# A change to a kernel

A Trainium2 kernel in Tile. Each change is traced through the code before it is run; then its result is given, and at the end why.

## The inputs

From the reference program:

~~~python
kernel_name = 'mk_recurrent_d2_jaxref_r4_2f8faf'
~~~

The reference program's inputs, by name, type and shape:

~~~text
L0_attn_x: float32 [2, 2048, 256]
L0_attn_qkv_w: float32 [256, 768]
L0_attn_qkv_b: float32 [768]
L0_attn_rq_w: float32 [256, 64]
L0_attn_rq_b: float32 [64]
L0_attn_rkv_w: float32 [256, 128]
L0_attn_rkv_b: float32 [128]
L0_attn_rout_w: float32 [64, 256]
L0_attn_rout_b: float32 [256]
L0_attn_out_w: float32 [256, 256]
L0_attn_out_b: float32 [256]
L0_attn_gl_w: float32 [16, 1]
L0_attn_gr_w: float32 [16, 1]
L0_ffn_Wr: float32 [8, 256]
L0_ffn_W1: float32 [8, 256, 1024]
L0_ffn_b1: float32 [8, 1024]
L0_ffn_Wo: float32 [1024, 256]
L0_ffn_bo: float32 [256]
L0_ffn_gamma: float32 [256]
L0_ffn_beta: float32 [256]
L1_attn_ln1_g: float32 [256]
L1_attn_ln1_b: float32 [256]
L1_attn_w_qkv: float32 [256, 768]
L1_attn_b_qkv: float32 [768]
L1_attn_w_out: float32 [256, 256]
L1_attn_b_out: float32 [256]
L1_attn_ln2_g: float32 [256]
L1_attn_ln2_b: float32 [256]
L1_attn_w1: float32 [256, 1024]
L1_attn_b1: float32 [1024]
L1_attn_w2: float32 [1024, 256]
L1_attn_b2: float32 [256]
L1_ffn_wqkv: float32 [2, 256, 1536]
L1_ffn_q_scale: float32 [2, 64]
L1_ffn_k_scale: float32 [2, 64]
L1_ffn_wo: float32 [2, 512, 256]
L1_ffn_ln_g: float32 [2, 256]
L1_ffn_ln_b: float32 [2, 256]
L1_ffn_w1: float32 [2, 256, 1364]
L1_ffn_b1: float32 [2, 1364]
L1_ffn_w2: float32 [2, 682, 256]
L1_ffn_b2: float32 [2, 256]
~~~

## The kernel

This version passes the check below. Parts that the changes do not touch are left out, as marked.

~~~python
from contextlib import ExitStack
import concourse.bass as bass
import concourse.tile as tile
from concourse import mybir
from concourse._compat import with_exitstack
F32 = mybir.dt.float32
AF = mybir.ActivationFunctionType
ALU = mybir.AluOpType
AX = mybir.AxisListType
P = 128
B, S, D = 2, 2048, 256
NT = B * S // P
TPB = S // P
GT = 4
GW = GT * P
NG = NT // GT
GPB = NG // B
E, FF = 8, 1024
I32 = mybir.dt.int32
FT = NT + E - 1
DH, INNER, HID = 64, 512, 682
HC = 6
BIG = 1e30
CAP = 1e29
@with_exitstack
def kernel_body(ctx: ExitStack, tc: tile.TileContext, io: dict, col: dict):
# ... lines 27 to 29 left out
    def sb(pool, shape, tag, bufs=None):
        kw = {} if bufs is None else {"bufs": bufs}
        return pool.tile(list(shape), F32, name=tag, tag=tag, **kw)
    const = ctx.enter_context(tc.tile_pool(name="const", bufs=1, side="left"))
    ps = ctx.enter_context(tc.tile_pool(name="ps", bufs=2, space=PS))
    def bank(tag):
        return ps.tile([P, 512], F32, name=tag, tag=tag, bufs=4 if tag == "s" else 2)
    cst = sb(const, [P, io["cst"].shape[1]], "cst")
    nc.sync.dma_start(cst, io["cst"])
    ident = cst[:, 0:128]
    mask_c, mask_d = cst[:, 128:256], cst[:, 256:448]
    cols = sb(const, io["cols"].shape, "cols")
    nc.sync.dma_start(cols, io["cols"])
    nhalf = sb(const, [P, 16], "nhalf")
    nc.vector.memset(nhalf, -0.5)
    def cc(name, i=0, p=P):
        return cols[0:p, col[name] + i : col[name] + i + 1]
# ... lines 47 to 51 left out
    ati = const.tile([P, NT], I32, name="ati", tag="ati")
    def copy(i, out, in_):
        if i % 2:
            nc.scalar.copy(out, in_)
        else:
            nc.vector.tensor_copy(out, in_)
    def bc(ap, axis, shape):
        return ap.unsqueeze(axis).to_broadcast(list(shape))
    def ln_moments(pool, mv, i, pieces):
        st = sb(pool, [P, 2, 6], "ln_st", 2)
        for j, piece in enumerate(pieces):
            nc.vector.bn_stats(st[:, j, :], piece)
        nc.vector.bn_aggr(mv[:, i, :], st[:, 0 : len(pieces), :].rearrange("p a b -> p (a b)"))
    def ln_rsqrt(rs, mv, eps):
        n = mv.shape[1]
        nc.gpsimd.tensor_scalar(rs, mv[:, :, 1], eps, 1.0, ALU.add, ALU.mult)
        nc.gpsimd.tensor_tensor(rs, rs, nhalf[:, 0:n], ALU.pow)
    def normalize(out, in_, mv, rs, i):
        nc.vector.tensor_scalar(out, in_, mv[:, i, 0:1], rs[:, i : i + 1], ALU.subtract, ALU.mult)
    def in_turn(*lanes):
        order = []
        for i, (a, b, lane) in enumerate(lanes):
            total, at = sum(w for w, _ in lane), 0.0
            for w, do in lane:
                order.append((a + (b - a) * (at + w / 2) / total, i, len(order), do))
                at += w
        for _, _, _, do in sorted(order, key=lambda x: x[:3]):
# ... lines 79 to 89 stand in the diff
                    rhs=kT[32 * s : 32 * s + 32, v, k0 : k0 + 64 * nk],
# ... lines 91 to 100 stand in the diff
                    sc[:, 192 * v : 192 * v + 64 * nk].rearrange("p (k j) -> p k j", j=64),
                    mask[:, mask.shape[1] - 64 * nk :].rearrange("p (k j) -> p k j", j=64),
                    mn[:, v : v + 1],
                )
            for v in range(2):
                w = pr[:, :, v, :]
                nc.scalar.activation(
                    w, w, AF.Exp, bias=mn[:, v : v + 1], scale=-1.0, accum_out=zs[:, v, blk, s : s + 1]
                )
            prs.append(pr)
        return prs
    copies = [0]
    def turned(pool, prs):
        pts = []
        for pr in prs:
            nk = pr.shape[1]
            tp = bank("tp")
            for k in range(nk):
                nc.tensor.transpose(
                    tp[:, k * P : (k + 1) * P], pr[:, k, :, :].rearrange("p v j -> p (v j)"), ident
                )
            pt = sb(pool, [P, nk, P], "pt", 4)
            copies[0] += 1
# ... lines 124 to 133 stand in the diff
                        rhs=pt[64 * v : 64 * v + 64, k, :],
                        start=(k == 0),
                        stop=(k == nk - 1),
                    )
    def sums():
        return [bank("acc").rearrange("p (b q) -> p b q", q=P) for _ in range(2)]
    def sums_out(pool, acc):
        aT = sb(pool, [P, 2, 2, P], "aT", 2)
        for v in range(2):
            copy(v, aT[:, v, :, :], acc[v][:, 0:2, :])
        return aT
    def divided(pool, aT, rz):
        tp = bank("tp").rearrange("p (v b n) -> p v b n", v=2, b=2)
# ... lines 147 to 150 left out
        for e in range(2):
            h = slice(64 * e, 64 * e + 64)
            nc.vector.tensor_tensor(
# ... lines 154 to 156 left out
                ALU.mult,
            )
        return o
    def project_q(hT, w, q, bq, c):
        mm = bank("s")
        for k in range(2):
            nc.tensor.matmul(mm, lhsT=w[:, k, c * P : (c + 1) * P], rhs=hT[:, k, :], start=(k == 0), stop=(k == 1))
        m3 = mm.rearrange("p (b q) -> p b q", q=64)
        be, bo = bq
        nc.scalar.activation(q[:, c, :, 0, :], m3, AF.Identity, bias=be[:, c : c + 1], scale=cc("even"))
        nc.vector.tensor_scalar(q[:, c, :, 1, :], m3, cc("odd"), bo[:, c : c + 1], ALU.mult, ALU.add)
    def project_k(hT, w, kT, bk, c):
        mm = bank("s")
# ... lines 170 to 173 left out
        if c:
            nc.scalar.activation(kT[:, c, P:], mm, AF.Identity, bias=cc(bk, c))
# ... lines 176 to 178 left out
        mm = bank("s")[:, 0 : 2 * P].rearrange("p (b n) -> p b n", b=2)
# ... lines 180 to 193 left out
        be = sb(pool, [P, 2], "bqe", 1)
        bo = sb(pool, [P, 2], "bqo", 1)
        b = cols[:, col[name] : col[name] + 2]
        nc.vector.tensor_scalar(be, b, cc("even"), None, ALU.mult)
        nc.vector.tensor_scalar(bo, b, cc("odd"), None, ALU.mult)
# ... lines 199 to 207 left out
        mm = bank("s")[:, 0:D]
# ... lines 209 to 224 left out
    wq = ctx.enter_context(tc.tile_pool(name="wq", bufs=1, side="left"))
    ph = ctx.enter_context(tc.tile_pool(name="ph", bufs=1, side="left"))
# ... lines 227 to 233 left out
        wqkv_d[l] = sb(wq, [P, 2, 3 * INNER], "d_wqkv")
# ... lines 235 to 246 left out
        xs, h = shifted_rows(pool, what, r), x[:, :, P:D]
# ... lines 248 to 255 left out
    def gate_head(r):
        x = G[:, group(r), :]
        lane = []
        if r < NG:
# ... lines 260 to 264 left out
                d["sg"] = sb(ph, [P, GT, D], "sg", 1)
# ... lines 266 to 273 left out
                nc.gpsimd.tensor_tensor(d["sg"][:, t, :], d["sg"][:, t, :], d["yg"][:, t, :], ALU.mult)
                nc.vector.tensor_tensor(x[:, t, :], x[:, t, :], d["sg"][:, t, :], ALU.add)
                ln_moments(ph, d["mv"], t, [x[:, t, :]])
            lane.append((0.1, fetch))
            lane += [(0.3, lambda t=t: gather(t)) for t in range(GT)]
            lane.append((3, lambda: None))
            lane.append((1, lambda: nc.scalar.activation(d["yg"], d["yg"], AF.Silu)))
            lane += [(1, lambda t=t: residual(t)) for t in range(GT)]
            lane.append((0.1, lambda: nc.sync.dma_start(rows_r[:, group(r), :], x)))
            lane.append((1, lambda: ln_rsqrt(d["rs"], d["mv"], 1e-5)))
            lane.append((2, lambda: None))
            for t in range(GT):
                lane.append((1, lambda t=t: normalize(x[:, t, :], x[:, t, :], d["mv"], d["rs"], t)))
        lane.append((0.1, lambda: shift(ph, "xs_a", r, x)))
        def turn(c):
            if r not in heads:
                heads[r] = sb(ph, [P, 2, GW], "hT", 2)
            tp = bank("tp")
            for t in range(GT):
                nc.tensor.transpose(
                    tp[:, t * P : (t + 1) * P], shifted["xs_a", r][:, t, :] if c else x[:, t, 0:P], ident
                )
            copy(c, heads[r][:, c, :], tp)
        return lane + [(1, lambda: turn(0)), (2, lambda: None), (1, lambda: turn(1))]
    with ExitStack() as l0_ctx, tc.manual_schedule(engines=ordered):
        def pool(name, bufs, side, ctx=l0_ctx):
            return ctx.enter_context(tc.tile_pool(name=name, bufs=bufs, side=side))
        dram = l0_ctx.enter_context(tc.tile_pool(name="dram", bufs=1, space=bass.MemoryType.DRAM))
        wa, pa, l0 = pool("wa", 1, "left"), pool("pa", 2, "left"), pool("l0", 1, "right")
        oh = sb(l0, [P, NT, E], "oh")
# ... lines 304 to 307 left out
        xn = sb(xp, [P, NT, D], "xn")
        for g in range(NG):
            nc.sync.dma_start(xn[:, g * GT : (g + 1) * GT, :], xin[:, g * GT : (g + 1) * GT, :])
            if g == 0:
                wr = sb(l0, [P, 2, E], "wr")
                nc.sync.dma_start(wr, io["WrT"].rearrange("(k p) e -> p k e", p=P))
                wqkv = sb(wa, [P, 2, 3 * D], "wqkv")
                nc.sync.dma_start(wqkv, io["L0_attn_qkv_w"].rearrange("(k p) n -> p k n", p=P))
                rqw = sb(wa, [P, 2, 64], "rqw")
                nc.sync.dma_start(rqw, io["L0_attn_rq_w"].rearrange("(k p) n -> p k n", p=P))
                rkvw = sb(wa, [P, 2, 128], "rkvw")
# ... lines 319 to 326 stand in the diff
        cst_a = sb(wa, [P, io["cst_a"].shape[1]], "cst_a")
        nc.sync.dma_start(cst_a, io["cst_a"])
        mask_a = cst_a[:, 0:192], cst_a[:, 192:384]
        mask_lat = cst_a[:, 384:512]
        desc = cst_a[:, 512:520]
        before = cst_a[:, 520:648]
        starts = cst_a[:, 648 : 648 + NT]
        places = cst_a[:, 648 + NT : 648 + NT + FT]
        bout, gl, gr = rows[:, 0:256], rows[:, 256:272], rows[:, 272:288]
        bv, brout, brv = halves[:, 0:128], halves[:, 128:256], halves[:, 256:288]
        zero = sb(wa, [P, D], "zero")
# ... lines 338 to 346 stand in the diff
            xT = xT_of(g)
            o = oh[:, g * GT : (g + 1) * GT, :]
            def moments(t):
                if not t:
                    d["mv"] = sb(xp, [P, GT, 2], "ln_mv", 3)
                    d["rs"] = sb(xp, [P, GT], "ln_rs", 3)
                ln_moments(xp, d["mv"], t, [xg[:, t, :]])
            def turn(c):
                tp = bank("tp")
                for t in range(GT):
                    nc.tensor.transpose(tp[:, t * P : (t + 1) * P], xg[:, t, c * P : (c + 1) * P], ident)
                copy(c, xT[:, c, :], tp)
            def logits():
                lg = d["lg"] = bank("s")[:, 0 : GT * E].rearrange("p (t e) -> p t e", t=GT)
                for t in range(GT):
                    for k in range(2):
                        nc.tensor.matmul(
                            lg[:, t, :],
                            lhsT=xT[:, k, t * P : (t + 1) * P],
# ... lines 366 to 372 left out
                nc.vector.tensor_tensor(o, o, bc(desc, 1, [P, GT, E]), ALU.mult)
# ... lines 374 to 378 left out
            lane += [(1, lambda c=c: turn(c)) for c in range(2)] + [(1, lambda: None), (1, logits)]
            return lane
        def route():
# ... lines 382 to 389 left out
                d["total"] = sb(xp, [P, NT, E], "total")
# ... lines 391 to 396 left out
                nc.vector.tensor_copy(cum[0], d["total"])
# ... lines 398 to 412 left out
                tiles = sb(xp, [P, E], "tiles")
# ... lines 414 to 423 left out
            def places_of():
# ... lines 425 to 427 left out
                nc.vector.tensor_tensor(row, row, bc(d["first"], 1, [P, NT, E]), ALU.add)
                nc.vector.tensor_tensor(row, row, oh, ALU.mult)
                at = sb(xp, [P, NT], "at")
# ... lines 431 to 444 left out
        pm, late = [], {}
        sorted_tiles = {}
        def open_experts():
            x_ctx.close()
            pm.append(pool("pm", 1, "right"))
            Wo = sb(pm[0], [P, FF // P, D], "Wo")
            nc.sync.dma_start(Wo, io["L0_ffn_Wo"].rearrange("(c p) n -> p c n", p=P))
            rows_b = load_rows(pm[0], "rows_b")
            late.update(Wo=Wo, **{n: rows_b[:, 256 * i : 256 * (i + 1)] for i, n in enumerate(("bo", "gamma", "beta"))})
        def expert_load(i):
            e = nc.sync.value_load(exi[0:1, i : i + 1], min_val=0, max_val=E - 1)
            d = sorted_tiles[i] = {}
            d["w"] = sb(pm[0], [P, 2 * FF + FF // P], "w1", 2)
            nc.sync.dma_start(d["w"], io["W1b"][bass.ds(e, 1), :, :].rearrange("o p n -> p (o n)"))
            d["xs"] = sb(pm[0], [P, D], "xs", 3)
            nc.sync.dma_start(d["xs"], xsort[i * P : (i + 1) * P, :])
        def expert(i):
            d = {}
            def begin():
                if i + 1 < FT:
                    expert_load(i + 1)
                d.update(sorted_tiles.pop(i))
                tp = bank("tp")
                for k in range(2):
                    nc.tensor.transpose(tp[:, k * P : (k + 1) * P], d["xs"][:, k * P : (k + 1) * P], ident)
# ... lines 470 to 472 left out
                nc.gpsimd.tensor_tensor(d["y"], d["xs"], late["bo"], ALU.add)
            def first():
                w = d["w"]
                it = d["it"] = sb(pm[0], [P, FF // P, P], "it", 2)
                for half in range(2):
                    mm = bank("s")
                    for c in range(4):
                        ic = 4 * half + c
                        for k in range(2):
                            nc.tensor.matmul(
                                mm[:, c * P : (c + 1) * P],
                                lhsT=w[:, k * FF + ic * P : k * FF + (ic + 1) * P],
                                rhs=d["xsT"][:, k, :],
                                start=(k == 0),
                                stop=(k == 1),
                            )
                    for c in range(4):
                        ic = 4 * half + c
                        nc.scalar.activation(
# ... lines 492 to 507 stand in the diff
                    ln_rsqrt(rs, mv, 1e-12)
            def end():
                y = d["y"]
                normalize(y, y, d["mv"], d["rs"], 0)
                nc.gpsimd.tensor_tensor(y, y, late["gamma"], ALU.mult)
                nc.gpsimd.tensor_tensor(y, y, late["beta"], ALU.add)
                nc.sync.dma_start(ysort[i * P : (i + 1) * P, :], y)
            return begin, first, lambda: second(0), lambda: second(1), end
# ... lines 516 to 529 left out
            return lane
        groups, values, zss, accs, scores, turns, outs = {}, {}, {}, {}, {}, {}, {}
        def head(g):
            d = groups[g] = {}
            gi = g % GPB
            nl = 16 * gi
            xT = xT_of(g)
# ... lines 537 to 545 stand in the diff
                    nc.gpsimd.tensor_copy(d["pooled"], groups[g - 1]["pooled"])
                    nc.gpsimd.tensor_copy(d["rk"], groups[g - 1]["rk"])
                else:
                    nc.gpsimd.memset(d["pooled"], 0.0)
                    nc.gpsimd.memset(d["rk"], 0.0)
            def pool_tokens():
                nc.vector.tensor_reduce(
# ... lines 553 to 578 stand in the diff
                    for k in range(2):
                        nc.tensor.matmul(
                            mm[64 * v : 64 * v + 64, 0:32],
                            lhsT=pooled[:, k, :],
                            rhs=rkvw[:, k, 64 + 32 * v : 96 + 32 * v],
                            start=(k == 0),
                            stop=(k == 1),
                        )
                nc.vector.scalar_tensor_tensor(d["rv"], mm[:, 0:32], 1.0 / 32, brv, ALU.mult, ALU.add)
            lane = [(0.5, begin), (0.5, pool_tokens)]
            lane += [(1, lambda c=c: project_q(xT, wqkv, d["q"], (bqe, bqo), c)) for c in range(2)]
            lane += [(1, lambda c=c: project_k(xT, wqkv, d["kT"], "a_bk", c)) for c in range(2)]
            return lane + [(1, latent_queries), (1, latent_keys)]
# ... lines 592 to 619 stand in the diff
                    )
            scores["latent", n] = pr, zl
        def scale_latent(n):
            pr, zl = scores["latent", n]
            nc.vector.tensor_scalar(zl, zl, 1e-30, None, ALU.max)
            nc.vector.reciprocal(zl, zl)
            nc.vector.tensor_tensor(pr, pr, bc(zl, 3, [P, 2, 2, 64]), ALU.mult)
        def turn_latent(n):
            pr, _ = scores.pop(("latent", n))
            tp = bank("tp")
            for blk in range(2):
                nc.tensor.transpose(
                    tp[:, blk * P : (blk + 1) * P], pr[:, blk, :, :].rearrange("p v j -> p (v j)"), ident
                )
            pt = turns["latent", n] = sb(pa, [P, 2, P], "ptl", 2)
            nc.scalar.copy(pt.rearrange("p k q -> p (k q)"), tp[:, 0 : 2 * P])
        def total_latent(n):
            accs[n] = sums()
            pt, rv = turns.pop(("latent", n)), groups[n // GT]["rv"]
            for v in range(2):
                nc.tensor.matmul(
                    accs[n][v][32 * v : 32 * v + 32, 2:4, :].rearrange("p b q -> p (b q)"),
                    lhsT=rv[64 * v : 64 * v + 64, :],
                    rhs=pt[64 * v : 64 * v + 64, :, :].rearrange("p b q -> p (b q)"),
                    start=True,
# ... lines 645 to 682 stand in the diff
                    mm[:, 0 : 2 * P].rearrange("p (b n) -> p b n", b=2),
                    bc(brout, 1, [P, 2, P]),
                    ALU.add,
                )
                d["g2"] = sb(pa, [P, 16, 16], "g2")
                nc.gpsimd.tensor_tensor(d["g2"], rem, bc(gr, 1, [P, 16, 16]), ALU.mult)
            return take, spread
        def finish(n):
            d = outs[n]
            def take():
                acc = accs.pop(n)
                d["aT"] = sums_out(pa, acc)
                zs = zss[n]
                nc.vector.tensor_scalar(zs, zs, 1e-30, None, ALU.max)
                nc.vector.reciprocal(zs, zs)
            def divide():
                d["o"] = divided(pa, d["aT"], zss.pop(n))
            lo = lambda: d["o"].rearrange("p b v s d -> p (b v s) d")
            def weigh():
                d["g1"] = sb(pa, [P, 16, 16], "g1")
                nc.gpsimd.tensor_tensor(d["g1"], lo(), bc(gl, 1, [P, 16, 16]), ALU.mult)
                nc.gpsimd.tensor_tensor(d["g1"], d["g1"], d["g2"], ALU.add)
                nc.gpsimd.tensor_tensor(lo(), lo(), d["rem"], ALU.subtract)
            def gate():
                d["gate"] = sb(pa, [P, 16], "gate")
                nc.vector.tensor_reduce(d["gate"], d["g1"], AX.X, ALU.add)
                nc.scalar.activation(d["gate"], d["gate"], AF.Exp, scale=-1.0)
            def mix():
                nc.vector.tensor_scalar(d["gate"], d["gate"], 1.0, None, ALU.add)
                nc.vector.reciprocal(d["gate"], d["gate"])
                nc.vector.tensor_tensor(lo(), lo(), bc(d["gate"], 2, [P, 16, 16]), ALU.mult)
                nc.gpsimd.tensor_tensor(lo(), lo(), d["rem"], ALU.add)
            def back():
                d["oT"] = turned_out(pa, d["o"].rearrange("p b v s d -> p b (v s d)"))
            def out():
                s = sb(pa, [P, D], "s")
                nc.vector.tensor_tensor(s, times_out(d["oT"], outw), bout, ALU.add)
                nc.sync.dma_start(rows_s[:, n, :], s)
                del outs[n]
            return [take, divide, weigh, gate, mix, back, out]
        def attention(g):
            lane = []
            none = lambda: None
# ... lines 726 to 750 stand in the diff
        turn_latent(0)
        flow = experts()
        shares = [0, 0, 0.36, 1, 1, 1, 1, 0.7]
        weight = sum(w for w, _ in flow) / sum(shares)
        sends = [(1, lambda t=t: send(t)) for t in range(NT)]
        for g in range(NG):
            lanes = [(0, 1, attention(g))]
            if g < NG - 1:
                lanes.append((0.05, 0.75, head(g + 1)))
# ... lines 760 to 764 left out
            if g == 2:
                lanes.append((0, 0.56, sends[11:]))
                lanes.append((0.57, 0.62, [(1, open_experts)] + [(1, lambda: expert_load(0))]))
            share, due = [], weight * shares[g]
            while flow and (due > 0 or g == NG - 1):
                due -= flow[0][0]
                share.append(flow.pop(0))
            if share:
                lanes.append((1 - shares[g] if g == 2 else 0, shares[g] if g == NG - 1 else 1, share))
            if g == NG - 2:
                lanes.append((0.5, 1, [(1, lambda: load_wqkv(0))]))
            if g == NG - 1:
                (_, fetch), *rest = gate_head(0)
                lanes += [(0.3, 0.4, [(1, fetch)]), (0.77, 1, rest)]
            in_turn(*lanes)
        for step in finish(NT - 1):
            step()
    wd = ctx.enter_context(tc.tile_pool(name="wd", bufs=1, side="left"))
    with tc.tile_pool(name="pd", bufs=2, side="left") as pd, tc.manual_schedule(engines=ordered):
        NR, NM = 2 * NG, 2 * NT
        wo, w1, w2 = {}, {}, {}
        def load_wo(l):
            wo[l] = sb(wd, [P, INNER // P, D], "d_wo")
            nc.sync.dma_start(wo[l], io["d_wo"][l].rearrange("(k p) n -> p k n", p=P))
        def load_w1(l):
            w1[l] = sb(wd, [P, 2, 2 * HC - 1, P], "d_w1")
            nc.sync.dma_start(
                w1[l].rearrange("p k c n -> p k (c n)"), io["d_w1"][l].rearrange("(k p) n -> p k n", p=P)
# ... lines 793 to 812 left out
        def weigh64(qT, kT, blk, nk):
            banks = [bank("s") for _ in range(2)]
# ... lines 815 to 825 left out
            prs = []
            for sc in banks:
                pr = sb(pd, [P, nk, 2, 64], "pr", 4)
                mn = sb(pd, [P, 2], "mn", 6)
# ... lines 830 to 853 left out
        x1s, tiles, scores, turns, accs, outs = {}, {}, {}, {}, {}, {}
# ... lines 855 to 873 left out
        def prepare(m):
# ... lines 875 to 891 left out
            def values():
# ... lines 893 to 934 left out
            def scale():
# ... lines 936 to 951 left out
        def score(i):
            n, blk = i // 2, i % 2
            scores[i] = weigh64(tiles[n]["0T"], tiles[n]["1T"], blk, min(3, i % (2 * TPB) + 1))
        def turn_weights(i):
            turns[i] = turned(pd, scores.pop(i))
        def sum_block(i):
# ... lines 958 to 962 left out
            keys = [(m, b) for m in (n - 1, n) for b in range(2)][blk : blk + 3][3 - min(3, i % (2 * TPB) + 1) :]
            collect64(turns.pop(i), accs[n], blk, [tiles[m]["v"][:, b, :, :] for m, b in keys])
        def divide(n):
            acc = accs.pop(n)
# ... lines 967 to 1010 left out
        def attention(r):
            lane = []
            for i in range(2 * GT * r, 2 * GT * (r + 1)):
                n, odd = i // 2 - 1, i % 2
                def turn(i=i, n=n, odd=odd):
                    turn_weights(i)
                    if n >= 0 and not odd:
                        divide(n)
                def small(i=i):
                    if i + 1 < 2 * NM:
                        score(i + 1)
                    sum_block(i)
# ... lines 1023 to 1028 left out
        def forward(r, t0=0, nt=GT):
# ... lines 1030 to 1045 left out
            def turn(c):
                tp = bank("tp")
                for i, t in enumerate(ts):
                    nc.tensor.transpose(
                        tp[:, i * P : (i + 1) * P], shifted["xs_b", r][:, t, :] if c else d["h2"][:, t, :], ident
                    )
                out = d["h2T"][:, c, 0:w]
                if c:
                    nc.scalar.activation(out, tp[:, 0:w], AF.Identity, bias=cc(f"d_lb{l}", c), scale=cc(f"d_lg{l}", c))
                else:
                    nc.vector.tensor_scalar(out, tp[:, 0:w], cc(f"d_lg{l}", c), cc(f"d_lb{l}", c), ALU.mult, ALU.add)
            def widen(cs):
# ... lines 1058 to 1067 left out
                for c in cs:
                    ge = sb(pd, [P, GW], "ge")[:, 0:w]
                    if c < HC - 1:
                        gate, linear, n = columns(2 * c), columns(2 * c + 1), P
                    else:
                        both, n = columns(2 * c), 64
                        gate, linear = both[64:P], both[0:64]
# ... lines 1075 to 1111 left out
        for r in range(NR):
            lanes.append((r, r + 1, attention(r)))
            ahead = [prepare(m) for m in range(GT * r + 2, min(GT * r + GT + 2, NM))]
# ... lines 1115 to 1128 left out
    cw_qkv = sb(wq, [P, 2, 3 * D], "d_wqkv")
# ... lines 1130 to 1132 left out
    w1 = sb(wd, [P, 2, 4 * D], "d_w1")
# ... lines 1134 to 1136 left out
    with tc.tile_pool(name="pc", bufs=2, side="left") as pc, tc.manual_schedule(engines=ordered):
# ... lines 1138 to 1144 left out
        groups, values, zss, accs, scores, turns, outs = {}, {}, {}, {}, {}, {}, {}
        def head(g):
# ... lines 1147 to 1169 left out
            def turn(c):
                if not c:
                    d["hT"] = sb(ph, [P, 2, GW], "hT", 2)
                tp = bank("tp")
                for t in range(GT):
                    nc.tensor.transpose(tp[:, t * P : (t + 1) * P], d["h"][:, t, c * P : (c + 1) * P], ident)
                affine(d["hT"][:, c, :], tp, c, "c_ln1_g", "c_ln1_b")
            def keys(c):
                if not c:
                    d["kT"] = sb(pc, [P, 2, P + GW], "kT")
                    if gi:
                        nc.gpsimd.tensor_copy(d["kT"][:, :, 64:P], groups[g - 1]["kT"][:, :, GW + 64 :])
# ... lines 1182 to 1200 left out
        def project_values(n):
            values[n] = project_v(pc, groups[n // GT]["hT"], cw_qkv, bv, n % GT)
        def score(i):
            n, strips = i // 2, ((0, 1), (2, 3))[i % 2]
            if i % 2 == 0:
                zss[n] = sb(pc, [P, 2, 2, 4], "zs", 3)
            g, zs = groups[n // GT], zss[n]
            banks = [bank("s").rearrange("p (b v n) -> p b v n", b=2, v=2) for _ in strips]
            for blk in range(2):
                bi = 2 * (n % GT) + blk
                for v in range(2):
                    for sc, st in zip(banks, strips):
                        h = slice(32 * st, 32 * st + 32)
                        nc.tensor.matmul(
                            sc[:, blk, v, :],
                            lhsT=g["q"][h, v, bi, :, :].rearrange("p e q -> p (e q)"),
                            rhs=g["kT"][h, v, 64 + 64 * bi : 192 + 64 * bi],
                            start=True,
                            stop=True,
                        )
            scores[i] = []
            for sc, st in zip(banks, strips):
                pr = sb(pc, [P, 4, 2, 64], "pr", 4)
                mn = sb(pc, [P, 2, 2], "mn", 6)
                parts = [(blk, v, pr[:, 2 * blk : 2 * blk + 2, v, :]) for blk in range(2) for v in range(2)]
                for blk, v, w in parts:
                    soften(
                        w,
                        sc[:, blk, v, :].rearrange("p (k j) -> p k j", j=64),
                        mask_c.rearrange("p (k j) -> p k j", j=64),
                        mn[:, blk, v : v + 1],
                    )
                for blk, v, w in parts:
                    nc.scalar.activation(
                        w, w, AF.Exp, bias=mn[:, blk, v : v + 1], scale=-1.0, accum_out=zs[:, v, blk, st : st + 1]
                    )
                scores[i].append(pr)
        def total(i):
            n, strips = i // 2, ((0, 1), (2, 3))[i % 2]
            if i % 2 == 0:
                accs[n] = sums()
            acc, pts = accs[n], turns.pop(i)
            before_v = values[n - 1] if n % TPB else zero_v
            vs = [(before_v, 1), (values[n], 0), (values[n], 1)]
            for blk in range(2):
                for k in range(2):
                    vt, h = vs[blk + k]
                    for v in range(2):
                        for pt, st in zip(pts, strips):
                            nc.tensor.matmul(
                                acc[v][32 * st : 32 * st + 32, blk, :],
                                lhsT=vt[64 * v : 64 * v + 64, h, 32 * st : 32 * st + 32],
                                rhs=pt[64 * v : 64 * v + 64, 2 * blk + k, :],
                                start=(k == 0),
                                stop=(k == 1),
                            )
        def finish(n):
            d = {}
            g, t = n // GT, n % GT
            def take():
                nc.vector.reciprocal(zss[n], zss[n])
                d["aT"] = sums_out(pc, accs.pop(n))
            def divide():
                d["o"] = divided(pc, d["aT"], zss.pop(n))
            def back():
# ... lines 1266 to 1273 left out
        def attention(g):
            lane = []
            none = lambda: None
            for n in range(GT * g, GT * (g + 1)):
                take, divide, back, out = finish(n - 1) if n else [none] * 4
                ahead = (lambda n=n: project_values(n + 1)) if n + 1 < NT else none
                for i, among in ((2 * n, (take, divide, back)), (2 * n + 1, (out, ahead, none))):
                    def turn(i=i):
                        turns[i] = turned(pc, scores.pop(i))
# ... lines 1283 to 1287 left out
        def forward(g, t0=0, nt=GT):
# ... lines 1289 to 1302 left out
            def turn(c):
                if not c:
                    d["h2T"] = sb(pc, [P, 2, GW], "h2T", 1)
                tp = bank("tp")
                for i, t in enumerate(ts):
                    nc.tensor.transpose(tp[:, i * P : (i + 1) * P], d["h2"][:, t, c * P : (c + 1) * P], ident)
                affine(d["h2T"][:, c, 0:w], tp[:, 0:w], c, "c_ln2_g", "c_ln2_b")
# ... lines 1310 to 1356 left out
def _constants():
# ... lines 1358 to 1361 left out
    mask_a = [np.where((j3 >= np.maximum(r, low)) & (j3 < r + 128), 0.0, BIG) for low in (1, 0)]
    mask_c = np.where(j <= r + 64, 0.0, BIG)
    mask_d = np.where((j3 >= r) & (j3 <= r + 128), 0.0, BIG)
    mask_lat = np.where(j - 64 < r // 32, 0.0, BIG)
# ... lines 1366 to 1371 left out
    half = np.arange(0, DH, 2, dtype=f)
# ... lines 1373 to 1375 left out
    base = (half + f(0.4 * DH)) / f(1.4 * DH)
    power = (t - f(S // 2)) / f(64.0)
    scale = base[None, :] ** power[:, None]
    cos, sin = np.cos(freqs), np.sin(freqs)
    rot = np.stack([f(-8.0) * cos * scale, cos / scale, f(-8.0) * sin * scale, sin / scale], 1).astype(f)
    return cst, cst_a, np.ascontiguousarray(rot)
# ... lines 1382 to 1386 left out
def _layout(a):
    import numpy as np
    d = {n: a[n] for n in _DIRECT}
    d["WrT"] = a["L0_ffn_Wr"].T
    w1 = a["L0_ffn_W1"].reshape(E, 2, P, FF).transpose(0, 2, 1, 3).reshape(E, P, 2 * FF)
    b1 = a["L0_ffn_b1"].reshape(E, FF // P, P).transpose(0, 2, 1)
    d["W1b"] = np.concatenate([w1, b1], 2)
    d["cst"], d["cst_a"], d["rot"] = _constants()
    w1 = np.zeros((2, D, 2 * HC - 1, P), np.float32)
    lin, gate = (a["L1_ffn_w1"][..., HID * h : HID * (h + 1)] for h in range(2))
    full = HC - 1
    w1[:, :, 0 : 2 * full : 2] = gate[..., : full * P].reshape(2, D, full, P)
    w1[:, :, 1 : 2 * full : 2] = lin[..., : full * P].reshape(2, D, full, P)
    w1[:, :, 2 * full, : HID - full * P] = lin[..., full * P :]
    w1[:, :, 2 * full, 64 : 64 + HID - full * P] = gate[..., full * P :]
    d["d_w1"] = w1.reshape(2, D, (2 * HC - 1) * P)
    w2 = np.zeros((2, HC * P, D), np.float32)
    w2[:, :HID] = a["L1_ffn_w2"]
    d["d_w2"] = w2
    d["d_wo"] = a["L1_ffn_wo"].reshape(2, 2, 2, 2, DH, D).transpose(0, 3, 2, 1, 4, 5).reshape(2, INNER, D)
    col, parts = {}, []
    def add(name, v):
        v = np.asarray(v, np.float32).reshape(-1)
        n = -(-v.size // P)
        c = np.zeros(n * P, np.float32)
        c[: v.size] = v
        col[name] = sum(p.shape[1] for p in parts)
        parts.append(c.reshape(n, P).T)
    odd = (np.arange(P) % 32) // 16
    add("even", np.where(odd == 0, -0.25, 0.0))
# ... lines 1417 to 1424 stand in the diff
    add("c_bk", a["L1_attn_b_qkv"][D : 2 * D])
    for l in range(2):
        add(f"d_lg{l}", a["L1_ffn_ln_g"][l])
        add(f"d_lb{l}", a["L1_ffn_ln_b"][l])
        add(f"d_b1a{l}", a["L1_ffn_b1"][l, :HID])
        add(f"d_b1g{l}", a["L1_ffn_b1"][l, HID:])
    d["cols"] = np.concatenate(parts, 1)
    def row(*vs):
        return np.concatenate([np.asarray(v).reshape(-1) for v in vs])[None, :]
    def even_odd(m):
# ... lines 1435 to 1445 stand in the diff
            a["L0_attn_qkv_b"][2 * D :].reshape(2, P),
            even_odd(a["L0_attn_rout_b"]).reshape(2, P),
            a["L0_attn_rkv_b"][64:].reshape(2, 32),
        ],
        1,
    )
    d["halves_c"] = a["L1_attn_b_qkv"][2 * D :].reshape(2, P)
    d["rows_b"] = row(a["L0_ffn_bo"], a["L0_ffn_gamma"], a["L0_ffn_beta"])
    d["rows_c"] = row(a["L1_attn_b_out"], a["L1_attn_b2"])
    d["rows_d"] = np.concatenate(
        [row(a["L1_ffn_b2"][l], a["L1_ffn_q_scale"][l], a["L1_ffn_k_scale"][l]) for l in range(2)]
    )
    return {n: np.ascontiguousarray(v) for n, v in d.items()}, col
def kernel(**inputs):
    import numpy as np
    import concourse.bacc as bacc
    from concourse.bass_utils import run_bass_kernel_spmd
    arrays, col = _layout({n: np.asarray(v) for n, v in inputs.items()})
    nc = bacc.Bacc("TRN2", target_bir_lowering=False, num_devices=1)
    io = {
        n: nc.dram_tensor(f"in_{n}_dram", v.shape, mybir.dt.from_np(v.dtype), kind="ExternalInput").ap()
        for n, v in arrays.items()
    }
    io["out"] = nc.dram_tensor("out_dram", (B, S, D), F32, kind="ExternalOutput").ap()
    with tile.TileContext(nc) as tc:
        kernel_body(tc, io, col)
    r = run_bass_kernel_spmd(nc, [{f"in_{n}_dram": v for n, v in arrays.items()}], core_ids=[0])
    return r.results[0]["out_dram"]
~~~

## The check

Each version is built for the chip and then run in the instruction-level simulator with its race detector on. The run must end, and the outputs must be finite and agree with the reference within bounds. A version can fail by a data race, a semaphore race, a deadlock, NaN or inf, wrong values, a read of memory that it has not written, or a refusal by the build. The simulator fills memory that was never written with NaN and refuses most reads of bytes that still belong to an earlier tile. Tile gives a tile its slot at its first write; tiles of one tag take their slots in the order in which the code first writes them, while other ready work may be reordered; a deadlock over slots is found when the kernel is built.

## Change 1, to the kernel above

~~~diff
--- before.py
+++ after.py
@@ -79,11 +79,11 @@
             do()
     def soften(pr, sc, mask, mn):
         nc.vector.tensor_tensor_reduce(pr, sc, mask, 1.0, CAP, ALU.add, ALU.min, mn)
-    def weigh16(pool, q, kT, bi, nk, mask, strips, zs, blk):
-        banks = [bank("s") for _ in strips]
+    def weigh16(pool, q, kT, bi, nk, mask, zs, blk, more=None):
+        banks = [bank("s") for _ in range(4)]
         k0 = P + 64 * (bi - nk + 1)
         for v in range(2):
-            for sc, s in zip(banks, strips):
+            for s, sc in enumerate(banks):
                 nc.tensor.matmul(
                     sc[:, 192 * v : 192 * v + 64 * nk],
                     lhsT=q[32 * s : 32 * s + 32, v, bi, :, :].rearrange("p e q -> p (e q)"),
@@ -91,10 +91,12 @@
                     start=True,
                     stop=True,
                 )
+        if more is not None:
+            more([sc[:, 384:448] for sc in banks])
         prs = []
-        for sc, s in zip(banks, strips):
+        for s, sc in enumerate(banks):
             pr = sb(pool, [P, nk, 2, 64], "pr", 4)
-            mn = sb(pool, [P, 2], "mn", 6)
+            mn = sb(pool, [P, 2], "mn", 8)
             for v in range(2):
                 soften(
                     pr[:, :, v, :],
@@ -124,10 +126,10 @@
             copy(copies[0], pt.rearrange("p k q -> p (k q)"), tp[:, 0 : nk * P])
             pts.append(pt)
         return pts
-    def collect16(pts, strips, acc, blk, nk, vs):
+    def collect16(pts, acc, blk, nk, vs):
         for k in range(nk):
             for v in range(2):
-                for pt, s in zip(pts, strips):
+                for s, pt in enumerate(pts):
                     nc.tensor.matmul(
                         acc[v][32 * s : 32 * s + 32, blk, :],
                         lhsT=vs[k][64 * v : 64 * v + 64, 32 * s : 32 * s + 32],
@@ -319,8 +321,8 @@
                 nc.sync.dma_start(rkvw, io["L0_attn_rkv_w"].rearrange("(k p) n -> p k n", p=P))
                 halves = load_halves(wa, "halves_a")
             if g == 1:
-                routw = sb(wa, [64, 2, 2, P], "routw")
-                nc.sync.dma_start(routw, io["a_rout_w"].rearrange("p (a b n) -> p a b n", a=2, b=2))
+                routw = sb(wa, [64, 2, P], "routw")
+                nc.sync.dma_start(routw, io["a_rout_w"].rearrange("p (e n) -> p e n", e=2))
                 outw = sb(wa, [P, 2, D], "outw")
                 nc.sync.dma_start(outw, io["a_out_w"].rearrange("(k p) n -> p k n", p=P))
                 rows = load_rows(wa, "rows_a")
@@ -338,9 +340,9 @@
         nc.vector.memset(zero, 0.0)
         nc.sync.dma_start(xsort.rearrange("(n p) d -> p n d", p=P), bc(zero, 1, [P, FT, D]))
         bqe, bqo = masked_biases(wa, "a_bq")
-        brq = sb(wa, [64, 2], "brq")
-        nc.vector.tensor_scalar(brq[:, 0:1], cc("a_brq", p=64), cc("even", p=64), None, ALU.mult)
-        nc.vector.tensor_scalar(brq[:, 1:2], cc("a_brq", p=64), cc("odd", p=64), None, ALU.mult)
+        brq = sb(wa, [P, 2], "brq")
+        nc.vector.tensor_scalar(brq[:, 0:1], cc("a_brq"), cc("even"), None, ALU.mult)
+        nc.vector.tensor_scalar(brq[:, 1:2], cc("a_brq"), cc("odd"), None, ALU.mult)
         def prep(g):
             d = {}
             xg = xn[:, g * GT : (g + 1) * GT, :]
@@ -492,16 +494,14 @@
                             it[:, ic, :], mm[:, c * P : (c + 1) * P], AF.Gelu, bias=w[:, 2 * FF + ic : 2 * FF + ic + 1]
                         )
             def second(half):
-                if not half:
-                    d["mm"] = bank("s")
-                mm, n = d["mm"], FF // P // 2
-                for ic in range(n * half, n * half + n):
+                y, h = d["y"], slice(P * half, P * half + P)
+                mm = bank("s")[:, 0:P]
+                for ic in range(FF // P):
                     nc.tensor.matmul(
-                        mm[:, 0:D], lhsT=d["it"][:, ic, :], rhs=late["Wo"][:, ic, :], start=(ic == 0), stop=(ic == 2 * n - 1)
+                        mm, lhsT=d["it"][:, ic, :], rhs=late["Wo"][:, ic, h], start=(ic == 0), stop=(ic == FF // P - 1)
                     )
+                nc.vector.tensor_tensor(y[:, h], mm, y[:, h], ALU.add)
                 if half:
-                    y = d["y"]
-                    nc.vector.tensor_tensor(y, mm[:, 0:D], y, ALU.add)
                     mv = d["mv"] = sb(pm[0], [P, 1, 2], "e_mv", 3)
                     rs = d["rs"] = sb(pm[0], [P, 1], "e_rs", 3)
                     ln_moments(pm[0], mv, 0, [y])
@@ -537,9 +537,9 @@
             def begin():
                 d["q"] = sb(pa, [P, 2, 2 * GT, 2, 64], "q")
                 d["kT"] = sb(pa, [P, 2, P + GW], "kT")
-                d["rq"] = sb(pa, [64, 2 * GT, 2, 64], "rq")
+                d["rq"] = sb(pa, [P, GT, 2, 64], "rq")
                 d["pooled"] = sb(pa, [P, 2, 64], "pooled")
-                d["rk"] = sb(pa, [64, 64], "rk")
+                d["rk"] = sb(pa, [P, 64], "rk")
                 d["rv"] = sb(pa, [P, 32], "rv")
                 if gi:
                     nc.gpsimd.tensor_copy(d["kT"][:, :, 0:P], groups[g - 1]["kT"][:, :, GW:])
@@ -553,26 +553,33 @@
                     d["pooled"][:, :, nl : nl + 16], xT.rearrange("p k (l w) -> p k l w", w=32), AX.X, ALU.add
                 )
             def latent_queries():
-                mm = bank("s")
+                mm = bank("s")[:, 0 : GW // 2].rearrange("p (t q) -> p t q", q=64)
                 for k in range(2):
-                    nc.tensor.matmul(mm[0:64, :], lhsT=rqw[:, k, :], rhs=xT[:, k, :], start=(k == 0), stop=(k == 1))
-                m3 = mm[0:64, :].rearrange("p (b q) -> p b q", q=64)
+                    for blk in range(2):
+                        nc.tensor.matmul(
+                            mm[64 * blk : 64 * blk + 64],
+                            lhsT=rqw[:, k, :],
+                            rhs=xT[:, k, :].rearrange("p (t b q) -> p b t q", b=2, q=64)[:, blk],
+                            start=(k == 0),
+                            stop=(k == 1),
+                        )
                 rq = d["rq"]
-                nc.scalar.activation(rq[:, :, 0, :], m3, AF.Identity, bias=brq[:, 0:1], scale=cc("even", p=64))
-                nc.vector.tensor_scalar(rq[:, :, 1, :], m3, cc("odd", p=64), brq[:, 1:2], ALU.mult, ALU.add)
+                nc.scalar.activation(rq[:, :, 0, :], mm, AF.Identity, bias=brq[:, 0:1], scale=cc("even"))
+                nc.vector.tensor_scalar(rq[:, :, 1, :], mm, cc("odd"), brq[:, 1:2], ALU.mult, ALU.add)
             def latent_keys():
                 mm = bank("s")
                 pooled = d["pooled"]
                 for k in range(2):
-                    nc.tensor.matmul(
-                        mm[0:64, 0:16],
-                        lhsT=rkvw[:, k, 0:64],
-                        rhs=pooled[:, k, nl : nl + 16],
-                        start=(k == 0),
-                        stop=(k == 1),
-                    )
+                    for h in range(2):
+                        nc.tensor.matmul(
+                            mm[64 * h : 64 * h + 64, 0:16],
+                            lhsT=rkvw[:, k, 0:64],
+                            rhs=pooled[:, k, nl : nl + 16],
+                            start=(k == 0),
+                            stop=(k == 1),
+                        )
                 nc.scalar.activation(
-                    d["rk"][:, nl : nl + 16], mm[0:64, 0:16], AF.Identity, bias=cc("a_brk", p=64), scale=1.0 / 32
+                    d["rk"][:, nl : nl + 16], mm[:, 0:16], AF.Identity, bias=cc("a_brk"), scale=1.0 / 32
                 )
                 mm = bank("s")
                 for v in range(2):
@@ -592,28 +599,29 @@
         def project_values(n):
             g, t = n // GT, n % GT
             values[n] = project_v(pa, xT_of(g), wqkv, bv, t)
-        def weigh_latent(n):
+        def score_latent(n, banks):
             g, t = n // GT, n % GT
             rq, rk = groups[g]["rq"], groups[g]["rk"]
-            banks = [bank("s")[:, 0:P].rearrange("p (b l) -> p b l", b=2) for _ in range(2)]
-            for blk in range(2):
-                for v in range(2):
-                    nc.tensor.matmul(
-                        banks[v][:, blk, :],
-                        lhsT=rq[32 * v : 32 * v + 32, 2 * t + blk, :, :].rearrange("p e q -> p (e q)"),
-                        rhs=rk[32 * v : 32 * v + 32, :],
-                        start=True,
-                        stop=True,
-                    )
+            for s, sc in enumerate(banks):
+                nc.tensor.matmul(
+                    sc,
+                    lhsT=rq[32 * s : 32 * s + 32, t, :, :].rearrange("p e q -> p (e q)"),
+                    rhs=rk[32 * s : 32 * s + 32, :],
+                    start=True,
+                    stop=True,
+                )
+            scores["latent", n] = banks
+        def weigh_latent(n):
+            banks = scores["latent", n]
             pr = sb(pa, [P, 2, 2, 64], "prl", 2)
             mn = sb(pa, [P, 2, 2], "mnl", 2)
             zl = sb(pa, [P, 2, 2], "zl", 2)
-            for v in range(2):
-                for blk in range(2):
+            for blk in range(2):
+                for v in range(2):
                     at = 64 - 2 * (2 * (n % TPB) + blk)
-                    soften(pr[:, blk, v, :], banks[v][:, blk, :], mask_lat[:, at : at + 64], mn[:, blk, v : v + 1])
-            for v in range(2):
-                for blk in range(2):
+                    soften(pr[:, blk, v, :], banks[2 * blk + v], mask_lat[:, at : at + 64], mn[:, blk, v : v + 1])
+            for blk in range(2):
+                for v in range(2):
                     w = pr[:, blk, v, :]
                     nc.scalar.activation(
                         w, w, AF.Exp, bias=mn[:, blk, v : v + 1], scale=-1.0, accum_out=zl[:, blk, v : v + 1]
@@ -645,38 +653,47 @@
                     stop=True,
                 )
         def split(i):
-            n, j = divmod(i, 4)
-            return n, j // 2, ((0, 1), (2, 3))[j % 2], min(3, 2 * (n % TPB) + j // 2 + 1)
+            n, blk = divmod(i, 2)
+            return n, blk, min(3, 2 * (n % TPB) + blk + 1)
         def score(i):
-            n, blk, strips, nk = split(i)
-            if i % 4 == 0:
+            n, blk, nk = split(i)
+            if not blk:
                 zss[n] = sb(pa, [P, 2, 2, 4], "zs", 3)
             d = groups[n // GT]
-            scores[i] = weigh16(pa, d["q"], d["kT"], 2 * (n % GT) + blk, nk, mask_a[blk], strips, zss[n], blk)
-        def turn(i):
-            turns[i] = turned(pa, scores.pop(i))
+            more = (lambda banks: score_latent(n + 1, banks)) if blk and n + 1 < NT else None
+            scores[i] = weigh16(pa, d["q"], d["kT"], 2 * (n % GT) + blk, nk, mask_a[blk], zss[n], blk, more)
+            if more is not None:
+                weigh_latent(n + 1)
+        def turn(i, half):
+            prs = scores[i][2 * half : 2 * half + 2]
+            turns[i] = turns.get(i, []) + turned(pa, prs)
         def total(i):
-            n, blk, strips, nk = split(i)
+            n, blk, nk = split(i)
             keys = [(m, h) for m in (n - 1, n) for h in range(2)][blk : blk + 3][3 - nk :]
-            collect16(turns.pop(i), strips, accs[n], blk, nk, [values[m][:, h, :] for m, h in keys])
+            del scores[i]
+            collect16(turns.pop(i), accs[n], blk, nk, [values[m][:, h, :] for m, h in keys])
         def latent_out(n):
             d = outs[n] = {}
             def take():
-                d["latT"] = sb(pa, [64, 2, P], "latT")
+                d["latT"] = sb(pa, [64, 2, 64], "latT")
                 for v in range(2):
-                    copy(v, d["latT"][32 * v : 32 * v + 32], accs[n][v][32 * v : 32 * v + 32, 2:4, :])
+                    h = slice(32 * v, 32 * v + 32)
+                    lat = d["latT"][h]
+                    acc = accs[n][v][h, 2:4, :].rearrange("p b (e q) -> p b e q", e=2)
+                    first, second = (cols[h, col[name] : col[name] + 1] for name in ("first", "second"))
+                    nc.scalar.activation(lat, acc[:, :, 0, :], AF.Copy, scale=first)
+                    nc.vector.scalar_tensor_tensor(lat, acc[:, :, 1, :], second, lat, ALU.mult, ALU.add)
             def spread():
                 mm = bank("s")
                 for blk in range(2):
                     for e in range(2):
-                        for f in range(2):
-                            nc.tensor.matmul(
-                                mm[64 * e : 64 * e + 64, blk * P : (blk + 1) * P],
-                                lhsT=d["latT"][:, blk, 64 * f : 64 * f + 64],
-                                rhs=routw[:, f, e, :],
-                                start=(f == 0),
-                                stop=(f == 1),
-                            )
+                        nc.tensor.matmul(
+                            mm[64 * e : 64 * e + 64, blk * P : (blk + 1) * P],
+                            lhsT=d["latT"][:, blk, :],
+                            rhs=routw[:, e, :],
+                            start=True,
+                            stop=True,
+                        )
                 rem = d["rem"] = sb(pa, [P, 16, 16], "rem")
                 nc.vector.tensor_tensor(
                     rem.rearrange("p (b h) d -> p b (h d)", b=2),
@@ -726,25 +743,30 @@
             for n in range(GT * g, GT * (g + 1)):
                 take, divide, weigh, gate, mix, back, out = finish(n - 1) if n else [none] * 7
                 take_latent, spread = latent_out(n)
-                ahead = [none] * 4
+                ahead = [none] * 3
                 if n + 1 < NT:
-                    ahead = [lambda f=f, n=n: f(n + 1) for f in (weigh_latent, scale_latent, turn_latent, project_values)]
+                    ahead = [lambda f=f, n=n: f(n + 1) for f in (scale_latent, turn_latent, project_values)]
                 among = [
-                    [[take], [divide, lambda n=n: total_latent(n)], [weigh]],
-                    [[take_latent], [gate], []],
-                    [[mix, spread], [ahead[0]], [back]],
-                    [[ahead[3], ahead[1]], [out], [ahead[2]]],
+                    [[take], [lambda n=n: total_latent(n)], [divide, take_latent, weigh, spread]],
+                    [[gate, ahead[0]], [], [mix, ahead[2], back, out, ahead[1]]],
                 ]
-                for j in range(4):
-                    i = 4 * n + j
-                    lane += [(1, lambda i=i: turn(i))] + [(0.3, f) for f in among[j][0]]
-                    if i + 1 < 4 * NT:
-                        lane.append((1, lambda i=i: score(i + 1)))
-                    lane += [(0.3, f) for f in among[j][1]] + [(1, lambda i=i: total(i))]
-                    lane += [(0.3, f) for f in among[j][2]]
+                for blk in range(2):
+                    i = 2 * n + blk
+                    def small(i=i, within=among[blk][1]):
+                        turn(i, 1)
+                        if i + 1 < 2 * NT:
+                            score(i + 1)
+                        for f in within:
+                            f()
+                        total(i)
+                    lane += [(1, lambda i=i: turn(i, 0))] + [(0.5, f) for f in among[blk][0]]
+                    lane += [(1, none), (2, small), (1, none)]
+                    for f in among[blk][2]:
+                        lane += [(0.5, f), (0.5, none)]
             return lane
         in_turn((0, 1, prep(0)), (0.5, 1.5, prep(1)), (0.9, 1.8, head(0)))
         project_values(0)
+        score_latent(0, [bank("s")[:, 0:64] for _ in range(4)])
         weigh_latent(0)
         score(0)
         scale_latent(0)
@@ -1417,8 +1439,10 @@
     add("odd", np.where(odd == 1, -0.25, 0.0))
     add("a_bq", a["L0_attn_qkv_b"][:D])
     add("a_bk", a["L0_attn_qkv_b"][D : 2 * D])
-    add("a_brq", a["L0_attn_rq_b"])
-    add("a_brk", a["L0_attn_rkv_b"][:64])
+    add("first", odd == 0)
+    add("second", odd == 1)
+    add("a_brq", np.tile(a["L0_attn_rq_b"], 2))
+    add("a_brk", np.tile(a["L0_attn_rkv_b"][:64], 2))
     for n in ("ln1_g", "ln1_b", "ln2_g", "ln2_b", "b1"):
         add("c_" + n, a["L1_attn_" + n])
     add("c_bq", a["L1_attn_b_qkv"][:D])
@@ -1435,11 +1459,8 @@
         return m.reshape(2, 4, 2, 16, -1).transpose(2, 0, 1, 3, 4).reshape(2, P, -1)
     d["a_out_w"] = even_odd(a["L0_attn_out_w"]).reshape(D, D)
     d["c_out_w"] = even_odd(a["L1_attn_w_out"]).reshape(D, D)
-    rout = even_odd(a["L0_attn_rout_w"].T).transpose(0, 2, 1).reshape(2, 2, 2, 16, P)
-    d["a_rout_w"] = np.zeros((2, 2, 16, 2, 2, P), np.float32)
-    for f in range(2):
-        d["a_rout_w"][:, f, :, f] = rout[:, :, f].transpose(1, 2, 0, 3)
-    d["a_rout_w"] = d["a_rout_w"].reshape(64, 4 * P)
+    rout = even_odd(a["L0_attn_rout_w"].T).transpose(0, 2, 1)
+    d["a_rout_w"] = rout.transpose(1, 0, 2).reshape(64, 2 * P)
     d["rows_a"] = row(a["L0_attn_out_b"], a["L0_attn_gl_w"], a["L0_attn_gr_w"])
     d["halves_a"] = np.concatenate(
         [
~~~

### Trace

1. Hunks in order.
- `weigh16` opens four "s" banks instead of two, calls an optional `more` on columns 384:448 of each, and raises "mn" from 6 to 8 slots.
- `collect16` loops over four `pts`.
- `routw` becomes [64, 2, P] and `brq` becomes [P, 2].
- `second` takes one bank per output half.
- `rq` becomes [P, GT, 2, 64] and `rk` becomes [P, 64]; `latent_queries` and `latent_keys` fill both 64-partition halves.
- `weigh_latent` is split into `score_latent` (PE) and `weigh_latent` (DVE, ACT).
- `split`, `score`, `turn` and `total` now index by (n, blk).
- `latT` becomes [64, 2, 64], with the fold done on ACT and DVE.
- The attention lane is rebuilt.
- Columns "first" and "second" are added, and "a_brq" and "a_brk" are tiled twice. `a_rout_w` is laid out anew.

2. Can `weigh16` obtain four "s" banks? The tag has `bufs=4`, so every earlier "s" tile must have all its readers earlier in program order. A bank held between lane steps would block the fourth matmul while its reader stood behind it. `second` used to hold `d["mm"]` over two steps; now each half opens `bank("s")[:, 0:P]` and reads it in the same call. `first`, `project_q`, `latent_keys`, `spread` and `out` also open and read within one step. `logits` stores `d["lg"]`, but it is the last item of its lane, and the line on `o` follows inside it, so no later prep step can hold it. Some lines of `route` and `places_of` are left out and cannot be checked.

3. Is the bank content sound inside `weigh16`? With nk=3, v=0 fills 0:192, v=1 fills 192:384, and latent fills 384:448, ending below 512. Each matmul is a complete group (`start=True, stop=True`). As the Trainium skill's PSUM page states, a starting matmul clears bits over the bank and quadrants but leaves data, so the earlier columns survive. Bank s is written only from rows 32s:32s+32, so two row tiles never meet in one bank. That closes the row-tile collision.

4. Are the latent tiles kept until read? `score` calls `weigh16`, whose `more` writes the banks, and then immediately `weigh_latent(n + 1)`, which reads `scores["latent", n]` as the list and overwrites it with `pr, zl`. No "s" allocation stands between. `prl` has two slots: writing n+1 reuses that of n-1, whose `turn_latent` came long before.

5. Strip mapping. `latent_queries` writes `mm[64 * blk : 64 * blk + 64]` from `"p (t b q) -> p b t q"` at `[:, blk]`, shape [128, 4, 64] into [64, 4, 64]. The row is 64 blk + 32 v + i, so s = 2 blk + v. `score_latent` pairs `rq[32 * s ...]` with `rk[32 * s ...]`, and `rk` holds the same 64 rows twice. `weigh_latent` reads `banks[2 * blk + v]`, which agrees. The two accumulating groups, k outer, lie in different quadrants (0-63 and 64-127), which the same page calls independent. Biases: `np.tile(..., 2)` gives 128 values, one column; "even" and "odd" have period 32, so both halves match.

6. Fold and output weights. Old row (v, f, i) was nonzero only for column block f, so the product used q-block f on those rows. New: `lat` = block 0 × first + block 1 × second, with first = (p%32)//16 == 0. For v=1, rows 32:64 use `cols[h, ...]` on the same partitions. New weights: `rout.transpose(1, 0, 2)` gives [64, e, P], matching `routw[:, e, :]`; the old `transpose(1, 2, 0, 3)` also placed (v, f, i) in rows and e, P in columns. Operand legality: the DVE instruction has one PSUM tensor, and `lat`, its pointer scalar and its output all start in quadrant v. ACT takes a [P,1] scale. The multiplied-out half was written by `total_latent` over all 256 columns, so zero never meets NaN.

7. Does `take_latent` read good data? Order for block 2n: `take` (n-1) pops the old acc; in `small`, `total_latent(n)` opens the two "acc" banks and writes 2:4, then `total(2n)` starts groups in columns 0:128. Bits of the latent columns are cleared in the quadrant but data stays. `take_latent` follows. Both old acc banks have had `sums_out` and their own `take_latent` by then, so two slots suffice.

8. Slots for one block. i=0: `turn(0,0)` reads pr 0,1; `turn(0,1)` reads 2,3; then `score(1)` writes four new "pr" in four slots, all released by transposes earlier on PE. "pt" fills four slots, all read by `total(0)` before `turn(1,0)`. "mn" has eight for four per call. `del scores[i]` precedes `turns.pop(i)`, and `turn(i,0)` starts the list through `turns.get(i, [])`.

9. First, group-crossing and last trips. Before the loop, `score_latent(0, ...)` and `weigh_latent(0)` precede `scale_latent(0)` and `turn_latent(0)`. `small` at i=0 scores block 1 and latent 1, then `scale_latent(1)` comes in block 1, and `turn_latent(1)` last.

Crossing: latent 4 is scored in `small` at i=6 and needs `groups[1]["rq"]` and `["rk"]`. Block 0 weighs 1+0.5+4+4 = 9.5, block 1 weighs 1+1+4+5 = 11, a group 4 × 20.5 = 82. That `small` has midpoint 61.5+1+0.5+1+1 = 65, or 0.793. The last `head` step lies at 0.05+0.7×6.5/7 = 0.70. The head is earlier, so no missing key and no unwritten read.

Last: i=30 gives n+1 = 16, so `more` is None; i=31 scores nothing.

10. Finish chain. `divide`, `weigh`, `mix`, `back` and `out` for n-1 keep their order; `rem` and `g2` of n-1 come from `spread(n-1)` one tile earlier. `spread(n)` writes `rem` before `mix(n-1)` reads its own, which takes exactly two slots. `project_values(n+1)` comes after `total(2n+1)` and before `total(2n+2)`.

11. `second`: eight matmuls into 128 columns per half; each adds into its half of `y`, written in `begin`; moments follow the second half. Space shrinks: `routw`, `rq` and `latT` halve, and "mn" grows by two small slots.

12. Weighing: no fault found in the printed lines. The riskiest access is the latent read of `groups[g + 1]` at the group edge, closed by 0.793 against 0.70. Next is the four-bank grab, closed by the per-half bank in `second`. The residue is unseen holders of "s" in the routing lines, which would show as a deadlock. The forecast is a pass.

Verdict before the run: it passes the check (chance of passing: 83 in 100).

### Result

The version passed the check.

## Why change 1 passed

A near version deadlocked:

~~~text
DeadlockException: Deadlock detected!
Tile d_wqkv_18852 (needed by I-18853, InstDMACopy from kernel.py::237) is waiting for a slot of tag 'd_wqkv' (without tag= or offset=, a tile's tag is its name) of pool 'wq' (bufs=1); all of that tag's slots are held by d_wqkv_10141.
Tile sg_12029 (needed by I-12030, InstDMACopy from kernel.py::268) is waiting for a slot of tag 'sg' (without tag= or offset=, a tile's tag is its name) of pool 'ph' (bufs=1); all of that tag's slots are held by sg_11091.
[cut]
~~~

From that version to this one:

~~~diff
--- before.py
+++ after.py
@@ -495,14 +495,12 @@
                         )
             def second(half):
-                if not half:
-                    d["mm"] = bank("s")
-                mm, n = d["mm"], FF // P // 2
-                for ic in range(n * half, n * half + n):
+                y, h = d["y"], slice(P * half, P * half + P)
+                mm = bank("s")[:, 0:P]
+                for ic in range(FF // P):
                     nc.tensor.matmul(
-                        mm[:, 0:D], lhsT=d["it"][:, ic, :], rhs=late["Wo"][:, ic, :], start=(ic == 0), stop=(ic == 2 * n - 1)
+                        mm, lhsT=d["it"][:, ic, :], rhs=late["Wo"][:, ic, h], start=(ic == 0), stop=(ic == FF // P - 1)
                     )
+                nc.vector.tensor_tensor(y[:, h], mm, y[:, h], ALU.add)
                 if half:
-                    y = d["y"]
-                    nc.vector.tensor_tensor(y, mm[:, 0:D], y, ALU.add)
                     mv = d["mv"] = sb(pm[0], [P, 1, 2], "e_mv", 3)
                     rs = d["rs"] = sb(pm[0], [P, 1], "e_rs", 3)
~~~

The tightest place is tag "s" with `bufs=4`: `weigh16` now opens four banks and, in `for v in range(2): for s, sc in enumerate(banks)`, writes all four before v=1 starts. No bank of the call can be freed earlier, since `soften` on v=1 needs matmuls behind the fourth bank's first write.

The line that keeps this right is `mm = bank("s")[:, 0:P]` in `second`, with its add to `y[:, h]` in the same call. The near version opened `d["mm"]` at half 0 and read it only at half 1, two lane steps that `in_turn` interleaves with attention. Where `small` falls between them, the fourth matmul waits for that bank, whose add needs half 1's matmuls, later on the in-order PE.

The message prints `d_wqkv` and `sg`, later waits, and is cut before any "s" tile; that these are knock-on is likely, but only `second` differs. The rule that a slot is freed only after its tile's last use, here the add's read of the bank, is Tile's; that PE is kept in code order is read from `tc.manual_schedule(engines=ordered)`, whose list `ordered` is not printed. The earlier kernel held `d["mm"]` too, protected by `weigh16` opening two banks. The deadlock was found while building, so nothing reached a chip.

The trace in hindsight. The forecast was right. Step 2 decided it: it named the four-bank grab, the held `d["mm"]` and the fourth matmul as the blocked one.

Step 9 is false in its last trip: "i=30 gives n+1 = 16, so `more` is None; i=31 scores nothing". NT = 2·2048/128 = 32, so `score(31)` has n+1 = 16 < 32 and passes `more`; the trips meant are i=62 (`score(63)`, n+1 = 32) and i=63. Its weights 9.5, 11 and 82, and 0.793 against 0.70, recount correctly.

Step 2's words on `logits` and `out` rest partly on left-out lines, and it left the routing lines open; the pass settles for the build that no holder there deadlocks.

To carry over. When a step begins to take every slot of a PSUM tag on an in-order engine, check each other user of that tag for a tile opened in one interleaved step and read in a later one.
